# A change to a kernel

A Trainium2 kernel in raw Bass. Each change is traced through the code before it is run; then its result is given, and at the end why.

## The inputs

From the reference program:

~~~python
kernel_name = 'mk_flamingo_gated_d2_seqx_r4_6a0ac6'
~~~

The reference program's inputs, by name, type and shape:

~~~text
x: float32 [8, 512, 256]
ctx_1024: float32 [8, 512, 256]
mask_Bx1xS2_if1: int32 [8, 1, 512]
g_xattn: float32 [2]
g_ffn: float32 [2]
L0_xattn_wq: float32 [256, 256]
L0_xattn_bq: float32 [256]
L0_xattn_wk: float32 [256, 256]
L0_xattn_bk: float32 [256]
L0_xattn_wv: float32 [256, 256]
L0_xattn_bv: float32 [256]
L0_xattn_wo: float32 [256, 256]
L0_xattn_bo: float32 [256]
L0_ffn_wg: float32 [256, 8]
L0_ffn_fc1_w: float32 [8, 1024, 256]
L0_ffn_fc1_b: float32 [8, 1024]
L0_ffn_fc2_w: float32 [8, 1024, 256]
L0_ffn_fc2_b: float32 [8, 256]
L0_ffn_ln_gamma: float32 [256]
L0_ffn_ln_beta: float32 [256]
L1_xattn_q_map: float32 [256, 256]
L1_xattn_k_map: float32 [256, 256]
L1_xattn_v_map: float32 [256, 256]
L1_xattn_output_map: float32 [256, 256]
L1_ffn_weight: float32 [256, 256]
L1_ffn_bias: float32 [256]
~~~

## The kernel

This version passes the check below. Parts that the changes do not touch are left out, as marked.

~~~python
from contextlib import ExitStack
import concourse.bass as bass
from concourse import mybir
F32 = mybir.dt.float32
BF16 = mybir.dt.bfloat16
F32R = mybir.dt.float32r
I32 = mybir.dt.int32
U32 = mybir.dt.uint32
ACT = mybir.ActivationFunctionType
ALU = mybir.AluOpType
AX = mybir.AxisListType
ds = bass.ds
P = 128
B, SEQ, D = 8, 512, 256
TPB = SEQ // P
NT = B * TPB
N = B * SEQ
KD = D // P
H, DH = 16, 16
G, HG = 4, 4
# ... lines 21 to 34 left out
FP8_MAX = 448.0
# ... lines 36 to 39 left out
def need(e, sem, value):
    if not isinstance(value, int) or value > 0:
        e.wait_ge(sem, value)
def rounds(e, lag, lead=0):
    def run(body):
        first, last = (lag + 3) // 2, (B - lead) // 2
# ... lines 46 to 68 left out
class Chain:
    def __init__(self, sem, per=0):
        self.sem, self.per, self.base, self.k = sem, per, 0, 0
    def begin(self, i):
        self.i, self.k = i, 0
    def end(self):
        assert self.k == self.per, (self.sem, self.k, self.per)
    def did(self, ins):
        ins.then_inc(self.sem, 1)
        self.k += 1
        return self.k
    def wait(self, eng, k=None):
        k = self.k if k is None else k
        need(eng, self.sem, self.i * self.per + k)
def build(nc, a, out, stop=99):
    ctx = ExitStack()
    with ctx:
        S = Shared()
        S.nc, S.a, S.out, S.w = nc, a, out, {}
        S.sem = lambda name: ctx.enter_context(nc.semaphore(name))
        S.stage_sems, S.sems_ctx = [], ExitStack()
        S.gates = S.sem("gates")
        def sb(name, shape, dt=F32):
            return ctx.enter_context(nc.sbuf_tensor(name, shape, dt))
# ... lines 93 to 95 left out
        S.X = sb("X", [P, NT, D])
        S.BIG = sb("BIG", [P, NT, D])
        S.ident = sb("ident", [P, P])
        S.identb = sb("identb", [P, P], BF16)
        S.onesb = sb("onesb", [P, P], BF16)
        S.triu = sb("triu", [P, P], BF16)
        S.onesrow = sb("onesrow", [1, P])
        S.rank8 = sb("rank8", [P, E])
        S.half = sb("half", [P, TPB])
        S.tg = sb("tg", [P, 4])
        for w in ("wq0", "wk0", "wv0", "wo0", "wq1", "wk1", "wv1", "wo1"):
# ... lines 107 to 112 left out
        S.b1T = sb("b1T", [P, E * KF])
        S.idx = sb("idx", [P, 2, NT])
        S.gate = sb("gate", [P, 2, NT])
        S.logit = sb("logit", [P, NT, E])
        S.onehot = sb("onehot", [P, 2 * E, NT], BF16)
# ... lines 118 to 123 stand in the diff
        S.extra = [dram(f"extra{l}", (6, N), BF16) for l in range(2)]
        S.disp = dram("disp", (E * CAP + 2 * N, D))
        S.ybuf = dram("ybuf", (E * CAP + P, D))
        stages = [setup, project, lambda S: attention(S, 0), route, place, experts, combine,
                  lambda S: attention(S, 1), merge, quantise]
        for n, stage in enumerate(stages):
# ... lines 130 to 132 left out
def scope(S, n):
    ctx = ExitStack()
    nc = S.nc
    return (ctx, lambda name, shape, dt=F32: ctx.enter_context(nc.sbuf_tensor(f"{n}_{name}", shape, dt)),
            lambda name, shape, dt=F32: ctx.enter_context(nc.psum_tensor(f"{n}_{name}", shape, dt)),
# ... lines 138 to 142 left out
    for sem in S.stage_sems:
        e.sem_clear(sem)
    S.stage_sems = []
def setup(S):
    nc, a = S.nc, S.a
    ctx, sb, ps, sem = scope(S, "s")
    with ctx:
# ... lines 150 to 159 left out
        ld_raw, ld, ld_mask, ld_g = sem("ld_raw"), sem("ld"), sem("ld_mask"), sem("ld_g")
        id0, idd, tr, ev, vc, st = sem("id0"), sem("idd"), sem("tr"), sem("ev"), sem("vc"), sem("st")
        with nc.Block() as block:
            @block.sync
            def _(e):
# ... lines 165 to 171 left out
                for w, src in (("wq1", "L1_xattn_q_map"), ("wk1", "L1_xattn_k_map"),
                               ("wv1", "L1_xattn_v_map"), ("wo1", "L1_xattn_output_map"), ("wg", "L0_ffn_wg")):
                    e.dma_start(S.w[w][:, :, :], a[src].rearrange("(k p) o -> p k o", p=P)).then_inc(ld, 16)
                    n += 1
                for w, src in (("bq", "L0_xattn_bq"), ("bk", "L0_xattn_bk")):
                    e.dma_start(S.w[w][:, :], a[src].rearrange("(k p) -> p k", p=P)).then_inc(ld, 16)
# ... lines 178 to 190 left out
            def _(e):
                e.memset(S.ident[:, :], 0.0).then_inc(id0, 1)
                e.memset(S.onesb[:, :], 1.0).then_inc(id0, 1)
                e.memset(S.half[:, :], -0.5).then_inc(idd, 1)
                e.memset(S.onesrow[:, :], 1.0).then_inc(idd, 1)
                need(e, id0, 2)
                e.affine_select(out=S.ident[:, :], in_=S.ident[:, :], compare_op=ALU.not_equal, fill=1.0,
                                base=0, pattern=[[-1, P]], channel_multiplier=1).then_inc(idd, 1)
                e.affine_select(out=S.triu[:, :], in_=S.onesb[:, :], compare_op=ALU.is_ge, fill=0.0,
                                base=0, pattern=[[1, P]], channel_multiplier=-1).then_inc(idd, 1)
                e.iota(S.rank8[:, :], pattern=[[-1, E]], base=E, channel_multiplier=0,
                       allow_small_or_imprecise_dtypes=True).then_inc(idd, 1)
            @block.tensor
            def _(e):
                need(e, idd, 5)
                need(e, ld_raw, 80)
                for j in range(4):
                    for k in range(KD):
                        for t in range(KD):
                            e.transpose(pw[j][:, k, t, :], raw[j][:, t, k * P:(k + 1) * P], S.ident[:, :]).then_inc(tr, 1)
                e.transpose(pb[:, :], b1raw[:, :], S.ident[0:E * KF, 0:E * KF]).then_inc(tr, 1)
            @block.scalar
            def _(e):
                need(e, ld_g, 32)
                e.activation(S.tg[:, :], gl[:, :], ACT.Tanh).then_inc(ev, 1)
                for j, w in enumerate(("wq0", "wk0", "wv0", "wo0")):
                    need(e, tr, 4 * j + 4)
                    e.activation(S.w[w][:, :, :], pw[j][:, :, :, :], ACT.Copy).then_inc(ev, 1)
                need(e, tr, 17)
                e.activation(S.b1T[:, :], pb[:, :], ACT.Copy).then_inc(ev, 1)
            @block.vector
            def _(e):
                c = Chain(vc)
                c.begin(0)
                c.did(e.memset(mzero[:, :, :], 0.0))
                c.did(e.memset(mone[:, :, :], 1.0))
                need(e, ld_mask, 16)
                c.did(e.tensor_scalar(mf[:, 0, :], mi[:, :], 0.0, -1.0, ALU.not_equal, ALU.add))
                c.wait(e)
                c.did(e.tensor_scalar(mf[:, 1, :], mf[:, 0, :], 1.0e9, None, ALU.mult))
                c.wait(e)
                split3(e, c, mf[:, 1, :], mf[:, 2, :], mparts[:, 0, :], mparts[:, 1, :], mparts[:, 2, :])
                need(e, idd, 5)
                c.did(e.tensor_copy(S.identb[:, :], S.ident[:, :]))
# ... lines 235 to 242 left out
class Norm:
    def __init__(self, S, sb, sem, n="", sets=2):
        self.S, self.sets = S, sets
# ... lines 246 to 251 left out
    def stats(self, e, b, j, src):
        need(e, self.agg, b * TPB)
        gate(self.S, e)
        for t in range(TPB):
            e.bn_stats(self.stats6[:, t, :], src[:, t, :]).then_inc(self.stated, 1)
# ... lines 257 to 260 left out
    def power(self, e, b, j):
        need(e, self.agg, (b + 1) * TPB)
        gate(self.S, e)
        e.tensor_scalar(self.var[j][:, :], self.mv[j][:, :, 1], 1e-5, None, ALU.add).then_inc(self.vard, 1)
        need(e, self.vard, b + 1)
        e.tensor_tensor(self.rstd[j][:, :], self.var[j][:, :], self.S.half[:, :], ALU.pow).then_inc(self.powed, 1)
    def apply(self, e, b, j, src, dst):
        need(e, self.agg, (b + 1) * TPB)
        need(e, self.powed, b + 1)
        for t in range(TPB):
            e.tensor_scalar(dst[:, t, :], src[:, t, :], self.mv[j][:, t, 0:1], self.rstd[j][:, t:t + 1],
                            ALU.subtract, ALU.mult).then_inc(self.normed, 1)
    def wait(self, e, b):
        need(e, self.normed, (b + 1) * TPB)
# ... lines 275 to 281 left out
def project(S):
    nc, a = S.nc, S.a
    ctx, sb, ps, sem = scope(S, "p")
    with ctx:
# ... lines 286 to 293 left out
        jobs = ("k0", "k1", "q0")
        full = {j: sb(f"full_{j}", [P, KD, SEQ]) for j in jobs}
        rest = {j: sb(f"rest_{j}", [P, KD, SEQ]) for j in jobs}
        va = [sb(f"va{l}", [P, TPB, H, VW]) for l in range(2)]
        pT = [ps(f"pT{j}", [P, KD, SEQ]) for j in range(2)]
        pJ = [ps(f"pJ{j}", [P, KD, SEQ]) for j in range(2)]
# ... lines 300 to 302 left out
        vc = sem("vc")
        pj = {j: sem(f"pj_{j}") for j in ("k0", "k1", "q0", "v0", "v1")}
        stp = {j: sem(f"stp_{j}") for j in jobs}
        vev = [sem(f"vev{l}") for l in range(2)]
        kst = {j: sem(f"kst_{j}") for j in ("k0", "k1", "q0", "v0", "v1")}
        FULL, P0, REST, P1, P2 = KD, KD + 1, KD + 2, KD + 3, KD + 4
        dst = {"k0": S.ks[0], "k1": S.ks[1], "q0": S.qs[0]}
# ... lines 310 to 316 stand in the diff
            need(e, mke, b)
            e.dma_start(mi[:, :], a["mask_Bx1xS2_if1"][ds(b, 1), 0, :].broadcast_to([P, SEQ])).then_inc(ld_m, 16)
            need(e, ld_x, 16 * b)
            e.dma_start(S.X[:, ds(b * TPB, TPB), :], a["x"][ds(b, 1), :, :].rearrange("o (t p) c -> p (o t) c", p=P)).then_inc(ld_x, 16)
        def store(e, j, b):
            if isinstance(b, int) and b < 0:
                return
            if j[0] == "v":
                l = int(j[1])
                need(e, vev[l], b + 1)
                e.dma_start(S.vs[l][ds(b * SEQ, SEQ), :].rearrange("(t p) c -> p t c", p=P),
                            va[l][:, :, :, :].rearrange("p t h c -> p t (h c)")).then_inc(kst[j], 16)
            else:
                need(e, stp[j], b * P2 + P2)
                for s in range(3):
                    store_part(e, dst[j], (Q_PLACE if j[0] == "q" else K_PLACE)[s], b, parts[j][:, s, :, :], kst[j])
        with nc.Block() as block:
            @block.sync
            def _(e):
                load(e, 0)
                @loop3(e, B)
                def _(b, last):
                    if not last:
                        load(e, b + 1)
# ... lines 341 to 351 stand in the diff
                    for t in range(KD):
                        for k in range(KD):
                            for pw, px in PASSES:
                                last = e.matmul(out[:, t, :], w[j][pw][:, k, t * P:(t + 1) * P], src[px][:, k, :],
# ... lines 356 to 358 left out
                def values(j, b, src):
                    for t in range(TPB):
                        for k in range(KD):
                            for px, pw in PASSES:
                                last = e.matmul(pV[:, t, :], src[px][:, k, t * P:(t + 1) * P], w[j][pw][:, k, :],
# ... lines 364 to 392 left out
            def _(e):
                @loop(e, B)
                def _(b):
                    nb.power(e, b, 0)
            @block.scalar
            def _(e):
                e.activation(bq4[:, :], S.w["bq"][:, :], ACT.Copy, scale=0.25).then_inc(one, 1)
                need(e, one, 2)
                for n, j in enumerate(raw):
                    e.activation(w[j][HI], raw[j][:, :, :], ACT.Copy).then_inc(whi, 1)
# ... lines 403 to 420 left out
                def _(b, last):
# ... lines 422 to 438 left out
                    for t in range(KD):
                        e.activation(full["q0"][:, t, :], pJ[0][:, t, :], ACT.Identity, bias=bq4[:, t:t + 1],
                                     scale=0.25).then_inc(stp["q0"], 1)
# ... lines 442 to 445 left out
            def _(e):
# ... lines 447 to 469 left out
                def remainder(j, b, first):
# ... lines 471 to 473 left out
                    else:
                        need(e, stp[j], b * P2 + P1)
                        e.tensor_tensor(parts[j][:, 2, :, :], rest[j][:, :, :], parts[j][:, 1, :, :], ALU.subtract).then_inc(stp[j], 1)
                @loop3(e, B)
                def _(b, last):
# ... lines 479 to 482 left out
                    for t in range(KD):
                        e.scalar_tensor_tensor(out=full["k0"][:, t, :], in0=pJ[0][:, t, :], scalar=S.w["bk"][:, t:t + 1],
                                               in1=mb[:, :], op0=ALU.add, op1=ALU.mult).then_inc(stp["k0"], 1)
# ... lines 486 to 489 left out
                    e.tensor_tensor(va[0][:, :, :, 0:DH], pV.rearrange("p t (h c) -> p t h c", h=H),
                                    S.w["bv_b"][:, :].rearrange("p (o h c) -> p o h c", o=1, h=H).broadcast_to([P, TPB, H, DH]),
                                    ALU.add).then_inc(vev[0], 1)
# ... lines 493 to 496 left out
                    e.tensor_tensor(hT[LO][:, :, :], pT[1][:, :, :], hT[HI][:, :, :], ALU.subtract).then_inc(htl, 1)
# ... lines 498 to 507 left out
def attention(S, l):
    nc = S.nc
    ctx, sb, ps, sem = scope(S, f"a{l}")
    SLOTS = 2 * TPB
    NMAX = HG * TPB
    LOADS = 16 * 7
    with ctx:
# ... lines 515 to 518 left out
        nmax = [sb(f"nmax{g}", [P, NMAX]) for g in range(G)]
        nrest = sb("nrest", [P, NMAX])
        nparts = sb("nparts", [P, P], BF16)
        nT = sb("nT", [3 * NMAX, P], BF16)
        osb = sb("osb", [P, SEQ])
        rden = sb("rden", [P, TPB, HG])
        pring = [ps(f"pring{j}", [P, SEQ]) for j in range(3)]
        USES = [("scores", j) for j in range(6)] + ["maxima"] + [("scores", j) for j in range(6, 15)] + [
# ... lines 527 to 536 stand in the diff
        if l == 0:
            zeros, zeroed, cleared = sb("zeros", [P, ZROWS, D]), sem("zeroed"), sem("cleared", keep=True)
        clear, ld_v = sem("clear"), [sem(f"ld_v{g}", keep=True) for g in range(G)]
        ld = [sem(f"ld{g}") for g in range(G)]
        mrow = [sem(f"mrow{g}") for g in range(G)]
        maxed, reduced, cut, nturned, nout = (sem(x) for x in ("maxed", "reduced", "cut", "nturned", "nout"))
        scored, exped, summed, oout, turned, rec, normed = (
            sem(x) for x in ("scored", "exped", "summed", "oout", "turned", "rec", "normed"))
# ... lines 545 to 556 left out
        with nc.Block() as block:
            @block.sync
            def _(e):
                def load(b, g):
                    at = ds(b * SEQ, SEQ)
                    for block, n, q_at, k_at in RUNS:
                        for buf, src, place in ((q, S.qs[l], q_at), (k, S.ks[l], k_at)):
                            e.dma_start(buf[g][block * DH:(block + n) * DH, :, :],
                                        src[g * HG:(g + 1) * HG, place:place + n, :, at].rearrange("h s d t -> (s d) h t")
                                        ).then_inc(ld[g], 16)
                    e.dma_start(k[g][PARTS_ROWS:ALL_ROWS, :, :],
                                S.extra[l][:, at].rearrange("s (o t) -> s o t", o=1).broadcast_to([6, HG, SEQ])
                                ).then_inc(ld[g], 16)
                def maxima(b, g):
                    need(e, nout, b * G + g + 1)
                    for s in range(3):
                        e.dma_start(q[g][MAX_ROWS + s:MAX_ROWS + s + 1, :, :].rearrange("o h (t c) -> o (h t) c", c=P),
                                    nT[s * NMAX:(s + 1) * NMAX, :]).then_inc(mrow[g], 16)
# ... lines 575 to 593 left out
            def _(e):
# ... lines 595 to 599 left out
                def parts(b, g):
# ... lines 601 to 636 left out
            def _(e):
                def bank_free(b, g, first, last, use):
                    u = USES.index(use) - 3
                    while True:
# ... lines 641 to 647 left out
                        n, held = b * G + g, USES[u]
# ... lines 649 to 660 left out
                def max_product(b, g, j, out):
                    h, t = j // TPB, j % TPB
                    e.matmul(out[:, :], q[g][0:MAX_ROWS, h, t * P:(t + 1) * P], k[g][0:MAX_ROWS, h, :],
                             start=True, stop=True).then_inc(maxed, 1)
                def turn_maxima(b, g, early=False):
                    need(e, cut, 4 * (b * G + g) + 5)
                    e.transpose(pturn_n[early], nparts[:, :], S.identb[:, :]).then_inc(nturned, 1)
# ... lines 668 to 682 left out
                def scores(b, g, first, s):
# ... lines 684 to 692 left out
                def body(e, b, g, first, last):
# ... lines 694 to 699 left out
                    def max_ahead(j):
                        if more:
                            bank_free(b, g, first, last, ("scores", j))
                            max_product(b2, g2, j, bank(("scores", j)))
                    for p in range(SLOTS // 2):
# ... lines 705 to 710 left out
                        if p == 1 and not (last and g == G - 1):
                            bank_free(b, g, first, last, "maxima")
                            turn_maxima(*ahead(b, g, 1))
# ... lines 714 to 716 left out
                            turn_outputs(n - 1)
                        scores(b, g, first, 2 * p)
# ... lines 719 to 735 stand in the diff
                need(e, normed, B * G - 1)
                turn_outputs(B * G - 1)
            @block.scalar
            def _(e):
                def take_outputs(n):
                    need(e, summed, (n + 1) * TPB)
                    need(e, turned, n)
                    e.activation(osb[:, :], pout[:, :], ACT.Copy).then_inc(oout, 1)
# ... lines 744 to 753 left out
                groups(body)(e)
                take_outputs(B * G - 1)
# ... lines 756 to 768 stand in the diff
                    need(e, nturned, n + 1)
                    pb, pg = (b, g - 1) if g else (b - 1, G - 1)
                    need(e, mrow[pg], 48 * pb + 48)
                    e.tensor_copy(nT[:, :], pturn_n[early][0:3 * NMAX, :]).then_inc(nout, 1)
                def normalise(b, g):
# ... lines 774 to 776 left out
                    e.reciprocal(rden[:, :, :], turn[:, :, :, DH]).then_inc(rec, 1)
                    need(e, rec, n + 1)
                    e.tensor_tensor(S.BIG[:, ds(b * TPB, TPB), g * HG * DH:(g + 1) * HG * DH].rearrange("p t (h c) -> p t h c", c=DH),
                                    turn[:, :, :, 0:DH],
                                    rden[:, :, :].rearrange("p t (h o) -> p t h o", o=1).broadcast_to([P, TPB, HG, DH]),
                                    ALU.mult).then_inc(normed, 1)
                def body(e, b, g, first, last):
                    ahead2 = None if last and g >= G - 2 else ahead(b, g, 2)
                    if ahead2:
                        reduce(*ahead2, range(0, 6))
                    if not (last and g == G - 1):
                        take_maxima(*ahead(b, g, 1))
                    if ahead2:
                        reduce(*ahead2, range(6, 15))
                    if not first:
# ... lines 792 to 801 stand in the diff
    return ds(b * TPB, TPB)
def turn(e, S, out, src):
    for k in range(KD):
        for t in range(TPB):
            last = e.transpose(out[:, k, t * P:(t + 1) * P], src[:, t, k * P:(k + 1) * P], S.ident[:, :])
# ... lines 807 to 814 left out
def route(S):
    nc = S.nc
    ctx, sb, ps, sem = scope(S, "r")
    with ctx:
# ... lines 819 to 827 left out
        staged, tra, ate, yd, ybd, upd, kept, trh, hte, ld, lkept = (
            sem(x) for x in ("staged", "tra", "ate", "yd", "ybd", "upd", "kept", "trh", "hte", "ld", "lkept"))
        with nc.Block() as block:
            @block.tensor
            def _(e):
# ... lines 833 to 844 left out
                def logits(b):
                    need(e, hte, b + 1)
                    need(e, lkept, b)
                    apply_weight(e, pL, hT, S.w["wg"]).then_inc(ld, 1)
# ... lines 849 to 851 left out
                def _(i, j, k):
                    if inside(i + 1):
                        turn_attention(i + 1)
                    if inside(i - 2):
                        logits(i - 2)
                    if inside(i + 1):
                        output(i + 1)
                    if inside(i - 1):
                        turn_normed(i - 1)
# ... lines 861 to 883 left out
                def _(i, j, k):
                    if inside(i + 1):
                        take_attention(i + 1)
                    if inside(i + 2):
                        stage(i + 2)
                    if inside(i - 1):
                        keep(i - 1)
                        take_normed(i - 1)
            @block.gpsimd
            def _(e):
                @rounds(e, 0)
                def _(b, j, k):
                    nb.power(e, b, j)
# ... lines 897 to 917 left out
def place(S):
    nc = S.nc
    ctx, sb, ps, sem = scope(S, "l")
    SET = 2
    sem = lambda name, keep=True: S.sem(f"l_{name}")
    S.fc = ExpertWeights(S)
    with ctx:
# ... lines 925 to 928 left out
        sel, pos, keep, off, spare, t1, t2, t3, t4 = (sb(x, [P, 2, NT]) for x in (
# ... lines 930 to 936 left out
        mm, sp, vc, exd, chosen, scaled = (sem(x) for x in ("mm", "sp", "vc", "exd", "chosen", "scaled"))
# ... lines 938 to 940 left out
        with nc.Block() as block:
            @block.tensor
            def _(e):
                need(e, chosen, 1)
                flat = S.onehot[:, :, :].rearrange("p e t -> p (e t)")
                e.matmul(pC[:, :, :].rearrange("p e t -> p (e t)"), S.triu[:, :], flat, start=True, stop=True).then_inc(mm, 1)
                e.matmul(pT[:, :, :].rearrange("p e t -> p (e t)"), S.onesb[:, :], flat, start=True, stop=True).then_inc(mm, 1)
                for w in range(S.fc.GROUPS):
                    S.fc.turn_fc1(e, 0, 0, w)
            @block.sync
            def _(e):
                S.fc.load_fc1(e, 0)
                S.fc.load_fc2(e, 0)
                S.fc.load_fc1(e, 1)
                S.fc.load_fc2(e, 1)
            @block.scalar
            def _(e):
                need(e, vc, 2)
                e.activation(ex[:, :, :], less[:, :, :], ACT.Exp).then_inc(exd, 1)
                @loop(e, B // SET)
                def _(i):
                    for j in range(SET):
                        need(e, put[j], 16 * 2 * TPB * i)
                        gate(S, e)
                        e.activation(rows[j][:, :, :], S.BIG[:, ds((i * SET + j) * TPB, TPB), :], ACT.Copy).then_inc(copied[j], 1)
            @block.vector
            def _(e):
# ... lines 968 to 1013 left out
                src = tot
                for n, d in enumerate((1, 2, 4, 8, 16)):
# ... lines 1016 to 1019 left out
                    src = dst
# ... lines 1021 to 1059 left out
                def _(i):
                    for j in range(SET):
                        need(e, put[j], 16 * 2 * TPB * i)
                        e.tensor_copy(at[j][:, :, :], S.row_put[:, :, ds((i * SET + j) * TPB, TPB)]).then_inc(listed[j], 1)
                        if isinstance(i, int) and j == SET - 1:
                            work_ahead()
# ... lines 1066 to 1073 left out
                def _(i):
                    for j in range(SET):
                        need(e, copied[j], i + 1)
                        need(e, listed[j], i + 1)
                        gate(S, e)
                        for kk in range(2):
                            for t in range(TPB):
                                e.indirect_dma_start(S.disp[:, :], bass.IndirectOffsetOnAxis(ap=at[j][:, kk, t:t + 1], axis=0),
                                                     rows[j][:, t, :], None).then_inc(put[j], 16)
# ... lines 1083 to 1085 left out
    S.sems_ctx = ExitStack()
class ExpertWeights:
    GROUPS = 4
    def __init__(self, S):
        self.S, self.ctx = S, ExitStack()
        sb = lambda name, shape, dt=F32: self.ctx.enter_context(S.nc.sbuf_tensor(f"fc_{name}", shape, dt))
        parts = lambda name, shape: [sb(f"{name}_{p}", shape, F32R) for p in ("hi", "lo")]
# ... lines 1093 to 1096 left out
        self.ldw1, self.ldw2, self.trw, self.wte, self.w2e = (
            S.sem(f"fc_{x}") for x in ("ldw1", "ldw2", "trw", "wte", "w2e"))
# ... lines 1099 to 1129 left out
def experts(S):
    nc, a = S.nc, S.a
    ctx, sb, ps, sem = scope(S, "e")
    with ctx:
        parts = lambda name, shape: [sb(f"{name}_{p}", shape, F32R) for p in ("hi", "lo")]
# ... lines 1135 to 1153 left out
                def _(i):
                    body(e, i, False)
# ... lines 1156 to 1278 left out
            def _(e):
                def body(e, i, last):
                    for mi in range(2 * NCH):
                        m = i * 2 * NCH + mi
                        need(e, ye, m + 1)
                        e.dma_start(S.ybuf[ds(m * CHUNK, CHUNK), :].rearrange("(t p) d -> p t d", p=P), y[mi % 2][:, :, :]
                                    ).then_inc(yst[mi % 2], 16)
                pairs(body)(e)
                for j in range(2):
                    need(e, yst[j], 16 * NCH * (E // 2))
    fc.ctx.close()
def combine(S):
    nc = S.nc
    ctx, sb, ps, sem = scope(S, "c")
    with ctx:
# ... lines 1294 to 1302 left out
        parts = sb("parts", [P, 3, KD, SEQ], BF16)
# ... lines 1304 to 1309 left out
        with nc.Block() as block:
# ... lines 1311 to 1330 left out
                def _(i, j, k):
                    nb1.power(e, i, 0)
                    if inside(i + 2):
                        list_rows(i + 2, j, k + 1)
                        gather(j)
                    nb2.power(e, i, j)
            @block.vector
            def _(e):
                @rounds(e, 2)
                def _(i, j, k):
                    b = i
                    if inside(b):
# ... lines 1343 to 1355 left out
                        for t in range(TPB):
                            e.scalar_tensor_tensor(out=r[:, t, :], in0=acc[:, 1, t, :], scalar=nb1.mv[0][:, t, 0:1],
                                                   in1=S.w["gamma_b"][:, :], op0=ALU.subtract, op1=ALU.mult).then_inc(centred, 1)
# ... lines 1359 to 1361 left out
                    if inside(b):
                        need(e, centred, (b + 1) * TPB)
                        need(e, nb1.powed, b + 1)
                        for t in range(TPB):
                            e.scalar_tensor_tensor(out=x[:, t, :], in0=r[:, t, :], scalar=nb1.rstd[0][:, t:t + 1], in1=x[:, t, :],
                                                   op0=ALU.mult, op1=ALU.add).then_inc(upd, 1)
                    if inside(i - 2):
                        need(e, cutq, (i - 2) * P2 + P0)
                        e.tensor_tensor(rest[:, :, :], full[:, :, :], parts[:, 0, :, :], ALU.subtract).then_inc(cutq, 1)
# ... lines 1371 to 1373 left out
                    if inside(i - 2):
                        need(e, cutq, (i - 2) * P2 + P1)
                        e.tensor_tensor(parts[:, 2, :, :], rest[:, :, :], parts[:, 1, :, :], ALU.subtract).then_inc(cutq, 1)
            @block.tensor
            def _(e):
                @loop(e, B)
                def _(b):
                    nb2.wait(e, b)
                    need(e, hte, b)
                    turn(e, S, pH, hn).then_inc(trh, 1)
                    need(e, hte, b + 1)
                    need(e, cutq, (b - 1) * P2 + FULL)
                    for t in range(KD):
                        for k in range(KD):
                            last = e.matmul(pQ[:, t, :], S.w["wq1"][:, k, t * P:(t + 1) * P], hT[:, k, :],
                                            start=(k == 0), stop=(k == KD - 1))
                    last.then_inc(qd, 1)
            @block.scalar
            def _(e):
                @loop(e, B)
                def _(b):
                    need(e, trh, b + 1)
                    need(e, qd, b)
                    e.activation(hT[:, :, :], pH[:, :, :], ACT.Copy).then_inc(hte, 1)
                    need(e, qd, b + 1)
                    need(e, cutq, b * P2)
                    e.activation(full[:, :, :], pQ[:, :, :], ACT.Copy, scale=0.25).then_inc(cutq, 1)
                    need(e, cutq, b * P2 + FULL)
                    need(e, qst, 96 * b)
                    e.activation(parts[:, 0, :, :], full[:, :, :], ACT.Copy).then_inc(cutq, 1)
                    need(e, cutq, b * P2 + REST)
                    e.activation(parts[:, 1, :, :], rest[:, :, :], ACT.Copy).then_inc(cutq, 1)
            @block.sync
            def _(e):
                @loop(e, B)
                def _(b):
                    need(e, cutq, (b + 1) * P2)
# ... lines 1411 to 1416 stand in the diff
    with ctx:
        att = sb("att", [P, TPB, D])
        attT = sb("attT", [P, KD, SEQ])
        nb = Norm(S, sb, sem)
# ... lines 1421 to 1427 stand in the diff
                    need(e, staged, b + 1)
                    need(e, ate, b)
                    turn(e, S, pA, att).then_inc(tra, 1)
                turn_attention(0)
                @rounds(e, 0, 1)
                def _(b, j, k):
                    if inside(b + 1):
                        turn_attention(b + 1)
# ... lines 1436 to 1441 stand in the diff
                    need(e, tra, b)
                    gate(S, e)
                    e.activation(att[:, :, :], S.BIG[:, tiles(b), :], ACT.Copy).then_inc(staged, 1)
                stage(0)
                @rounds(e, 0, 1)
                def _(b, j, k):
                    need(e, tra, b + 1)
                    need(e, yd, b)
# ... lines 1450 to 1462 stand in the diff
                        x = S.X[:, tiles(i), :]
                        need(e, yd, i + 1)
                        e.scalar_tensor_tensor(out=x, in0=pY[:, :, :], scalar=S.tg[:, 1:2], in1=x, op0=ALU.mult,
                                               op1=ALU.add).then_inc(upd, 1)
                        need(e, upd, i + 1)
                        nb.stats(e, i, j, x)
                    if inside(i - 1):
                        b = i - 1
                        need(e, staged, b + 1)
                        nb.apply(e, b, 1 - j, S.X[:, tiles(b), :], S.BIG[:, tiles(b), :])
                        nb.wait(e, b)
                        e.tensor_reduce(S.amax[:, ds(b, 1)], S.BIG[:, tiles(b), :], AX.XY, ALU.max,
                                        apply_absolute_value=True).then_inc(maxed, 1)
# ... lines 1476 to 1511 stand in the diff
                        need(e, fin, i * 4 + 2 * j + 2)
                        e.dma_start(S.out[ds(i * 2 + j, 1), :, :].rearrange("o (t p) d -> p (o t) d", p=P),
                                    o[j][:, :, :]).then_inc(st[j], 16)
                for j in range(2):
# ... lines 1516 to 1522 stand in the diff
                    for j in range(2):
                        need(e, sc[j], i * ROUNDED + MASKED)
                        gate(S, e)
# ... lines 1526 to 1536 stand in the diff
                    e.activation(v[j][:, :, :], S.BIG[:, tiles(b), :], ACT.Copy, scale=scale[:, 0:1]).then_inc(sc[j], 1)
# ... lines 1538 to 1540 left out
                def _(b, j, i):
                    if inside(b):
                        need(e, trv, b + 1)
                        need(e, yd, b)
                        e.activation(vqT[:, :, :], pV[:, :, :], ACT.Copy).then_inc(vte, 1)
                    if inside(b + 2):
# ... lines 1547 to 1558 stand in the diff
                        b = i * 2 + j
                        need(e, sc[j], (i + 1) * ROUNDED)
                        need(e, vte, b)
                        for k in range(KD):
                            for t in range(TPB):
                                last = e.transpose(pV[:, k, t * P:(t + 1) * P], vq[j][:, t, k * P:(k + 1) * P], S.identb[:, :])
                        last.then_inc(trv, 1)
                        need(e, vte, b + 1)
                        need(e, fin, i * 4)
                        apply_weight(e, pY[j], vqT, wqT).then_inc(yd, 1)
            @block.vector
            def _(e):
# ... lines 1571 to 1578 stand in the diff
                c.did(e.reciprocal(rec[:, :], amc[:, :]))
                c.wait(e)
                c.did(e.tensor_scalar(scale[:, :], rec[:, :], FP8_MAX, None, ALU.mult))
# ... lines 1582 to 1598 stand in the diff
                def output(b, i, j):
                    need(e, yd, b + 1)
                    need(e, st[j], 16 * i)
                    need(e, fin, b * 2)
                    for t in range(TPB):
                        ins = e.scalar_tensor_tensor(out=t1[:, t, :], in0=pY[j][:, t, :], scalar=inv[:, 0:1],
                                                     in1=S.w["fb_b"][:, :], op0=ALU.mult, op1=ALU.add)
                    ins.then_inc(fin, 1)
                    need(e, fin, b * 2 + 1)
                    e.scalar_tensor_tensor(out=o[j][:, :, :], in0=t1[:, :, :], scalar=S.tg[:, 3:4],
                                           in1=S.X[:, tiles(b), :], op0=ALU.mult, op1=ALU.add).then_inc(fin, 1)
                exponents(0, 0)
                @rounds(e, 1, 1)
                def _(b, j, i):
                    if inside(b + 1):
                        exponents(i + j, 1 - j)
                    if inside(b):
                        need(e, sc[j], i * ROUNDED + ADDED)
                        need(e, trv, b)
                        e.tensor_tensor(big[j][:, :, :], v[j][:, :, :], m[j][:, :, :], ALU.add).then_inc(sc[j], 1)
                        need(e, sc[j], i * ROUNDED + MADE)
                        e.tensor_tensor(vq[j][:, :, :], big[j][:, :, :], m[j][:, :, :], ALU.subtract).then_inc(sc[j], 1)
                    if inside(b - 1):
                        output(b - 1, i + j - 1, 1 - j)
# ... lines 1623 to 1641 left out
~~~

## The check

Each version is built for the chip and then run in the instruction-level simulator with its race detector on. The run must end, and the outputs must be finite and agree with the reference within bounds. A version can fail by a data race, a semaphore race, a deadlock, NaN or inf, wrong values, a read of memory that it has not written, or a refusal by the build. The simulator fills memory that was never written with NaN and refuses most reads of bytes that still belong to an earlier tile.

## Change 1, to the kernel above

~~~diff
--- before.py
+++ after.py
@@ -118,6 +118,7 @@
         S.row_put = sb("row_put", [P, 2, NT], I32)
         S.row_get = sb("row_get", [P, 2, NT], I32)
         S.amax = sb("amax", [P, B])
+        S.wrscale = sb("wrscale", [P, 1])
         S.qs = [dram(f"qs{l}", (H, 3, DH, N), BF16) for l in range(2)]
         S.ks = [dram(f"ks{l}", (H, 3, DH, N), BF16) for l in range(2)]
         S.vs = [dram(f"vs{l}", (N, H * VW)) for l in range(2)]
@@ -310,7 +311,7 @@
         raw = {"k0": S.w["wk0"], "v0": S.w["wv0"], "k1": S.w["wk1"], "v1": S.w["wv1"], "q0": S.w["wq0"]}
         w = {j: [sb(f"w_{j}_{p}", [P, KD, D], F32R)[:, :, :] for p in ("hi", "lo")] for j in raw}
         whi, wlo = sem("whi"), sem("wlo")
-        parts = {j: sb(f"parts_{j}", [P, 3, KD, SEQ], BF16) for j in jobs}
+        parts = {j: sb(f"parts_{j}", [P, 3, KD, SEQ], BF16) for j in ("k0", "k1", "q0")}
         def load(e, b):
             need(e, trc, b)
             e.dma_start(cin[:, :, :], a["ctx_1024"][ds(b, 1), :, :].rearrange("o (t p) c -> p (o t) c", p=P)).then_inc(ld_c, 16)
@@ -341,11 +342,10 @@
                     for j, by in (("v0", 0), ("q0", 1), ("k0", 0), ("v1", 0), ("k1", 0)):
                         store(e, j, b - by)
                 store(e, "q0", B - 1)
-                for j in ("k0", "k1"):
-                    need(e, kst[j], 96 * B)
+                need(e, kst["k0"], 96 * B)
                 for j in ("v0", "v1"):
                     need(e, kst[j], 16 * B)
-                S.stored = [(kst["q0"], 96)]
+                S.stored = [(kst["q0"], 96), (kst["k1"], 96)]
             @block.tensor
             def _(e):
                 def product(j, b, src, out):
@@ -527,10 +527,11 @@
             "outputs", ("scores", 15)]
         assert len(USES) == NMAX + 2 and len(USES) % 3 == 0
         bank = lambda use: pring[USES.index(use) % 3]
-        early_bank = lambda j: pring[j % 2]
+        EARLY = [(0, j) for j in range(NMAX)] + [(1, j) for j in range(6)] + ["maxima"] + [
+            (1, j) for j in range(6, NMAX)]
         pturn = bank("outputs")[:, :].rearrange("p (t c) -> p t c", c=P)
         pturn_n = {early: ring[:, 0:P // 2].bitcast(BF16)[0:P, :]
-                   for early, ring in ((False, bank("maxima")), (True, pring[2]))}
+                   for early, ring in ((False, bank("maxima")), (True, pring[EARLY.index("maxima") % 3]))}
         pscore = [ps(f"pscore{j}", [P, 2, SEQ]) for j in range(2)]
         pout = ps("pout", [P, SEQ])
         ld_ones = [sem(f"ld_ones{g}") for g in range(G)]
@@ -719,17 +720,20 @@
                         max_ahead(4 * p + 3)
                         scores(b, g, first, 2 * p + 1)
                 need(e, clear, 1)
-                for g in range(G):
-                    if g < 2:
+                for u, use in enumerate(EARLY):
+                    if u >= 3:
+                        held = EARLY[u - 3]
+                        need(e, *((nout, 1) if held == "maxima" else (reduced, held[0] * NMAX + held[1] + 1)))
+                    if use == "maxima":
+                        turn_maxima(0, 0, early=True)
+                        continue
+                    g, j = use
+                    if j == 0:
                         need(e, ld[g], LOADS)
+                        need(e, ld_ones[g], 16)
+                    max_product(0, g, j, pring[u % 3])
+                for g in (2, 3):
                     need(e, ld_ones[g], 16)
-                    if g >= 2:
-                        continue
-                    for j in range(NMAX):
-                        need(e, reduced, g * NMAX + j - 1)
-                        max_product(0, g, j, early_bank(j))
-                    if g == 0:
-                        turn_maxima(0, 0, early=True)
                 groups(body)(e)
                 for t in (TPB - 2, TPB - 1):
                     values(B - 1, G - 1, t)
@@ -756,13 +760,13 @@
             @block.vector
             def _(e):
                 e.memset(pout[:, :], 0.0).then_inc(clear, 1)
-                def reduce(b, g, js, bank_of=lambda j: bank(("scores", j))):
+                def reduce(b, g, js, early=False):
                     n = b * G + g
                     for j in js:
                         if j == 0:
                             need(e, cut, 4 * n - 11)
                         need(e, maxed, n * NMAX + j + 1)
-                        e.tensor_reduce(nmax[g][:, j:j + 1], bank_of(j)[:, :], AX.X, ALU.max,
+                        e.tensor_reduce(nmax[g][:, j:j + 1], (pring[EARLY.index((g, j)) % 3] if early else bank(("scores", j)))[:, :], AX.X, ALU.max,
                                         negate=True).then_inc(reduced, 1)
                 def take_maxima(b, g, early=False):
                     n = b * G + g
@@ -792,10 +796,10 @@
                         normalise(*((b, g - 1) if g else (b - 1, G - 1)))
                     if ahead2:
                         reduce(*ahead2, range(15, NMAX))
-                reduce(0, 0, range(NMAX), early_bank)
-                reduce(0, 1, range(2), early_bank)
+                reduce(0, 0, range(NMAX), early=True)
+                reduce(0, 1, range(6), early=True)
                 take_maxima(0, 0, early=True)
-                reduce(0, 1, range(2, NMAX), early_bank)
+                reduce(0, 1, range(6, NMAX), early=True)
                 groups(body)(e)
                 normalise(B - 1, G - 1)
 def tiles(b):
@@ -1411,6 +1415,13 @@
                     for s in range(3):
                         store_part(e, S.qs[1], Q_PLACE[s], b, parts[:, s, :, :], qst)
                 S.stored = [(qst, 96)]
+EXP_BITS = 0x7F800000
+def mask_exponent(e, out, src):
+    return e.tensor_scalar(out.bitcast(I32), src.bitcast(I32), EXP_BITS, None, ALU.bitwise_and)
+def make_m(e, out, src):
+    return e.tensor_scalar(out, src, 2.0 ** -6, 1.5 * 2.0 ** 20, ALU.max, ALU.mult)
+def quantised_weight(S):
+    return S.w["wk0"][:, 0, :].bitcast(BF16).rearrange("p (k o) -> p k o", k=KD)
 def merge(S):
     nc = S.nc
     ctx, sb, ps, sem = scope(S, "m")
@@ -1421,7 +1432,18 @@
         pA = ps("pA", [P, KD, SEQ])
         pY = ps("pY", [P, TPB, D])
         staged, tra, ate, yd, upd, maxed = (sem(x) for x in ("staged", "tra", "ate", "yd", "upd", "maxed"))
+        w = S.w["wq0"]
+        wmax, wmaxg, wmaxc, wrec, wscale = (sb(x, [P, 1]) for x in ("wmax", "wmaxg", "wmaxc", "wrec", "wscale"))
+        wv, we, wm, wa = (sb(x, [P, KD, D]) for x in ("wv", "we", "wm", "wa"))
+        wq = sb("wq", [P, KD, D], BF16)
+        pW = ps("pW", [P, KD, D], BF16)
+        ldw, wred, wvc, wtr, wte = (sem(x) for x in ("ldw", "wred", "wvc", "wtr", "wte"))
+        W_STEPS = 10
         with nc.Block() as block:
+            @block.sync
+            def _(e):
+                e.dma_start(w[:, :, :], S.a["L1_ffn_weight"].rearrange("(t p) c -> p t c", p=P)).then_inc(ldw, 16)
+                need(e, ldw, 16)
             @block.tensor
             def _(e):
                 def turn_attention(b):
@@ -1436,6 +1458,11 @@
                     need(e, ate, b + 1)
                     need(e, upd, b)
                     apply_weight(e, pY, attT, S.w["wo1"]).then_inc(yd, 1)
+                need(e, wvc, W_STEPS)
+                for k in range(KD):
+                    for t in range(KD):
+                        last = e.transpose(pW[:, k, t * P:(t + 1) * P], wq[:, t, k * P:(k + 1) * P], S.identb[:, :])
+                last.then_inc(wtr, 1)
             @block.scalar
             def _(e):
                 def stage(b):
@@ -1450,13 +1477,39 @@
                     e.activation(attT[:, :, :], pA[:, :, :], ACT.Copy).then_inc(ate, 1)
                     if inside(b + 1):
                         stage(b + 1)
+                need(e, wtr, 1)
+                e.activation(quantised_weight(S), pW[:, :, :], ACT.Copy).then_inc(wte, 1)
             @block.gpsimd
             def _(e):
+                need(e, wvc, 1)
+                e.partition_all_reduce(wmaxg[:, :], wmax[:, :], P, bass.bass_isa.ReduceOp.max).then_inc(wred, 1)
                 @rounds(e, 0)
                 def _(b, j, k):
                     nb.power(e, b, j)
             @block.vector
             def _(e):
+                c = Chain(wvc)
+                c.begin(0)
+                need(e, ldw, 16)
+                c.did(e.tensor_reduce(wmax[:, :], w[:, :, :], AX.XY, ALU.max, apply_absolute_value=True))
+                need(e, wred, 1)
+                c.did(e.tensor_scalar(wmaxc[:, :], wmaxg[:, :], 1e-12, None, ALU.max))
+                c.wait(e)
+                c.did(e.reciprocal(wrec[:, :], wmaxc[:, :]))
+                c.wait(e)
+                c.did(e.tensor_scalar(wscale[:, :], wrec[:, :], FP8_MAX, None, ALU.mult))
+                c.wait(e)
+                c.did(e.reciprocal(S.wrscale[:, :], wscale[:, :]))
+                c.did(e.tensor_scalar(wv[:, :, :], w[:, :, :], wscale[:, 0:1], None, ALU.mult))
+                c.wait(e)
+                c.did(mask_exponent(e, we[:, :, :], wv[:, :, :]))
+                c.wait(e)
+                c.did(make_m(e, wm[:, :, :], we[:, :, :]))
+                c.wait(e)
+                c.did(e.tensor_tensor(wa[:, :, :], wv[:, :, :], wm[:, :, :], ALU.add))
+                c.wait(e)
+                c.did(e.tensor_tensor(wq[:, :, :], wa[:, :, :], wm[:, :, :], ALU.subtract))
+                assert c.k == W_STEPS
                 @rounds(e, 1)
                 def _(i, j, k):
                     if inside(i):
@@ -1476,36 +1529,27 @@
 def quantise(S):
     nc, a = S.nc, S.a
     ctx, sb, ps, sem = scope(S, "q")
-    EXP_BITS = 0x7F800000
     with ctx:
-        w = sb("w", [P, KD, D])
-        am, amg, amc, rec, scale, rscale = (sb(x, [P, 2]) for x in ("am", "amg", "amc", "rec", "scale", "rscale"))
+        am, amg, amc, rec, scale, rscale = (sb(x, [P, 1]) for x in ("am", "amg", "amc", "rec", "scale", "rscale"))
         inv = sb("inv", [P, 1])
         v = [sb(f"v{j}", [P, TPB, D]) for j in range(2)]
         m = [sb(f"m{j}", [P, TPB, D]) for j in range(2)]
         big = [sb(f"big{j}", [P, TPB, D]) for j in range(2)]
         vq = [sb(f"vq{j}", [P, TPB, D], BF16) for j in range(2)]
-        wq = sb("wq", [P, KD, D], BF16)
-        wqT = sb("wqT", [P, KD, D], BF16)
+        wqT = quantised_weight(S)
         vqT = sb("vqT", [P, KD, SEQ], BF16)
         t1 = sb("t1", [P, TPB, D])
         o = [sb(f"o{j}", [P, TPB, D]) for j in range(2)]
-        pW = ps("pW", [P, KD, D], BF16)
         pV = ps("pV", [P, KD, SEQ], BF16)
         pY = [ps(f"pY{j}", [P, TPB, D]) for j in range(2)]
-        ldw, vc, red, wsc, wtr, wte = (sem(x) for x in ("ldw", "vc", "red", "wsc", "wtr", "wte"))
+        vc, red = sem("vc"), sem("red")
         sc = [sem(f"sc{j}") for j in range(2)]
         trv, vte, yd, fin = sem("trv"), sem("vte"), sem("yd"), sem("fin")
         st = [sem(f"st{j}") for j in range(2)]
         SCALED, MASKED, ADDED, MADE, ROUNDED = 1, 2, 3, 4, 5
-        def mask_exponent(e, out, src):
-            return e.tensor_scalar(out.bitcast(I32), src.bitcast(I32), EXP_BITS, None, ALU.bitwise_and)
-        def make_m(e, out, src):
-            return e.tensor_scalar(out, src, 2.0 ** -6, 1.5 * 2.0 ** 20, ALU.max, ALU.mult)
         with nc.Block() as block:
             @block.sync
             def _(e):
-                e.dma_start(w[:, :, :], a["L1_ffn_weight"].rearrange("(t p) c -> p t c", p=P)).then_inc(ldw, 16)
                 @loop(e, B // 2)
                 def _(i):
                     for j in range(2):
@@ -1516,7 +1560,7 @@
                     need(e, st[j], 16 * (B // 2))
             @block.gpsimd
             def _(e):
-                need(e, vc, 2)
+                need(e, vc, 1)
                 e.partition_all_reduce(amg[:, :], am[:, :], P, bass.bass_isa.ReduceOp.max).then_inc(red, 1)
                 @loop(e, B // 2)
                 def _(i):
@@ -1526,11 +1570,7 @@
                         make_m(e, m[j][:, :, :], m[j][:, :, :]).then_inc(sc[j], 1)
             @block.scalar
             def _(e):
-                need(e, vc, 6)
-                e.activation(v[1][:, 0:KD, :], w[:, :, :], ACT.Copy, scale=scale[:, 1:2]).then_inc(wsc, 1)
-                need(e, wtr, 1)
-                e.activation(wqT[:, :, :], pW[:, :, :], ACT.Copy).then_inc(wte, 1)
-                need(e, wsc, 5)
+                need(e, vc, 4)
                 def scaled(b, i, j):
                     need(e, sc[j], i * ROUNDED)
                     gate(S, e)
@@ -1547,12 +1587,6 @@
                         scaled(b + 2, i + 1, j)
             @block.tensor
             def _(e):
-                need(e, wsc, 5)
-                for k in range(KD):
-                    for t in range(KD):
-                        last = e.transpose(pW[:, k, t * P:(t + 1) * P], wq[:, t, k * P:(k + 1) * P], S.identb[:, :])
-                last.then_inc(wtr, 1)
-                need(e, wte, 1)
                 @loop(e, B // 2)
                 def _(i):
                     for j in range(2):
@@ -1571,8 +1605,6 @@
                 c = Chain(vc)
                 c.begin(0)
                 c.did(e.tensor_reduce(am[:, 0:1], S.amax[:, :], AX.X, ALU.max))
-                need(e, ldw, 16)
-                c.did(e.tensor_reduce(am[:, 1:2], w[:, :, :], AX.XY, ALU.max, apply_absolute_value=True))
                 need(e, red, 1)
                 c.did(e.tensor_scalar(amc[:, :], amg[:, :], 1e-12, None, ALU.max))
                 c.wait(e)
@@ -1582,17 +1614,8 @@
                 c.wait(e)
                 c.did(e.reciprocal(rscale[:, :], scale[:, :]))
                 c.wait(e)
-                c.did(e.tensor_tensor(inv[:, :], rscale[:, 0:1], rscale[:, 1:2], ALU.mult))
-                need(e, wsc, 1)
-                mask_exponent(e, big[1][:, 0:KD, :], v[1][:, 0:KD, :]).then_inc(wsc, 1)
-                need(e, wsc, 2)
-                make_m(e, m[1][:, 0:KD, :], big[1][:, 0:KD, :]).then_inc(wsc, 1)
-                need(e, wsc, 3)
-                e.tensor_tensor(t1[:, 0:KD, :], v[1][:, 0:KD, :], m[1][:, 0:KD, :], ALU.add).then_inc(wsc, 1)
-                need(e, wsc, 4)
-                e.tensor_tensor(wq[:, :, :], t1[:, 0:KD, :], m[1][:, 0:KD, :], ALU.subtract).then_inc(wsc, 1)
-                c.wait(e)
-                need(e, wsc, 5)
+                c.did(e.tensor_tensor(inv[:, :], rscale[:, :], S.wrscale[:, :], ALU.mult))
+                c.wait(e)
                 def exponents(i, j):
                     need(e, sc[j], i * ROUNDED + SCALED)
                     mask_exponent(e, m[j][:, :, :], v[j][:, :, :]).then_inc(sc[j], 1)
~~~

### Trace

1. The diff in order.
- Persistent SBUF gains `S.wrscale` [P,1].
- `project`: the `parts` dictionary gets an explicit key tuple. The closing wait on `kst["k1"]` goes, and `(kst["k1"], 96)` joins `S.stored`.
- `attention`: `early_bank` becomes the `EARLY` list, rotating over three `pring` banks. The early `pturn_n` bank, the PE prologue and the Vector prologue follow it.
- Module level: `EXP_BITS`, `mask_exponent`, `make_m`, `quantised_weight` (a bf16 view of `S.w["wk0"]`).
- `merge`: the weight is loaded into `S.w["wq0"]`, reduced, scaled, rounded, turned through `pW`, and written to the view. New semaphores are `ldw, wred, wvc, wtr, wte`.
- `quantise`: the weight path, `wsc`, `wtr`, `wte` and `pW` go; the two-column statistics become one column; `inv` uses `S.wrscale`.

2. `parts`. `jobs = ("k0", "k1", "q0")`, so the explicit tuple gives the same buffers in the same order. Nothing moves.

3. `S.stored`. Each image of k1 posts 96, since the removed wait was `96 * B` with B = 8. The entry (sem, 96) therefore has the right unit. Could attention 1 read `S.ks[1]` too early? That depends on attention 0 consuming every entry up to 768. The consuming lines are left out; the value is a list of pairs, and q0 already goes that way. Could the last k1 store still be reading `parts_k1` when attention 0 writes those bytes? Image 7 of k1 is issued before `store(e, "q0", B - 1)`, and `parts_k1` lies 6144 B below `parts_q0`. The attention footprint, including `ZROWS`, is not printed. This cannot be closed; it remains a risk and not a finding.

4. `EARLY` positions. There are 16 entries for group 0, six for group 1, "maxima" at u = 22, and ten more at u = 23 to 32. 22 % 3 = 1, so the early turn uses `pring[1]`.
- u = 3, use (0,3): held (0,0), waits `reduced` 1; bank 0 is free.
- u = 16, use (1,0): held (0,13), waits 14. It also waits `ld[1]` and `ld_ones[1]`.
- u = 22: held (1,3), waits 20, then `cut` 5.
- u = 23: held (1,4), waits 21. u = 24: held (1,5), waits 22.
- u = 25, use (1,7), bank 1: held "maxima", waits `nout` 1.
- u = 32: held (1,12), waits 29; bank 2.

Each wait names exactly the last reader of that bank.

5. Vector side. It reduces (0,0) 0..15 and (0,1) 0..5, then runs `take_maxima`, then reduces 6..15. `maxed` rises in PE issue order: (1,j) is number 16+j+1 and the turn does not count in it, which matches `n * NMAX + j + 1`. Does a cycle form at the turn? PE at u = 22 needs `reduced` 20 and `cut` 5. Vector reaches 22 reductions without the turn, because `need(e, cut, 4 * n - 11)` is negative for n = 1. The cut needs group 0's maxima. Vector then waits `nturned` 1, which PE supplies. `mrow[3]` is waited at 48 * (-1) + 48 = 0, which is skipped. PE can run two products past the turn and then waits `nout`, which Vector supplies. No cycle.

6. Hand-over to the steady ring. The last holders are (1,13) on bank 0, (1,14) on bank 1 and (1,15) on bank 2, reduced at counts 30, 31 and 32. The interior of `bank_free` is left out. Before the change, bank 0 held (1,14) until 31 and bank 1 held (1,15) until 32. PE therefore had to be ordered after 31 before scores 0 on bank 0, and after 32 before scores 1 on bank 1. Those unchanged orders cover the new needs of 30 and 31. Bank 2 now needs 32 before scores 2. The generic holder three back from index 2 is `("scores", 15)` of the previous lookahead, count 32, and scores 1 comes earlier on the PE queue with 32 already met. Closed.

7. `ld_ones` for groups 2 and 3 is still waited by the two-trip loop before `groups(body)`; 0 and 1 are waited at j == 0. Transpose and product never share a bank at one time, so the clearing of written bits by the turn touches no open sum.

8. The `wq0` and `wk0` bytes. Printed readers are `raw` in `project`; attention, route and combine use the extra parts, `wo*`, `wg` and `wq1`. The DMA in `merge` lands long after project. `S.w["wk0"][:, 0, :]` is 256 fp32, which gives 512 bf16, viewed as 2 x 256: the old `wqT` shape. It is 1024 B inside the 2048 B tensor.

9. The `wvc` chain: reduce 1, clamp 2, `wrec` 3, `wscale` 4, `wrscale` 5, `wv` 6, `we` 7, `wm` 8, `wa` 9, `wq` 10; `W_STEPS` is 10. Is each same-engine read held? The Trainium skill's Vector page says the drain does not protect a read-after-write. `wmaxc` is waited at 2, `wrec` at 3, `wscale` at 4 before both of its readers, `wv` at 6, `we` at 7, `wm` at 8, `wa` at 9. `wmaxg` is guarded by `wred` 1, and Pool reads `wmax` after `wvc` 1. All held.

10. Engine order in `merge`. Vector finishes the chain before its rounds. Pool does the all-reduce first, then `power`, whose first `agg` comes after the chain. PE waits `wvc` 10 only after its rounds, then raises `wtr`; Scalar waits `wtr` after its own rounds. None of the rounds needs PE's tail. No cycle.

11. PSUM in `merge`: `pA` 4096 B, `pY` 4096 B, `pW` 1024 B, so 5 banks of 8. Four bf16 128-column transposes write unit-step even runs, legal by the PSUM page, and ACT may read bf16. Pool touches only SBUF here. SBUF growth is four 2048 B tensors plus 1024 B and five small [P,1] ones in a stage with few buffers; a full total cannot be formed.

12. `wte` is never waited, and `quantise` PE reads the view without a wait on it. Does anything order it? `S.amax` is written as the last Vector instruction of `merge`, its `maxed` has no waiter, and `quantise` reads it at once with no semaphore. For `S.amax`, written and read by Vector, that correctness can only come from the block end, and the ACT write to `wk0`, read by PE, crosses the same boundary and likely rests on it too. `S.wrscale` does also.

13. `quantise` counts: `am` 1, `amc` 2, `rec` 3, `scale` 4, `rscale` 5, `inv` 6. Pool waits 1, Scalar waits 4, and `inv` is waited at 6 before `output`. No surviving line waits `wsc`, `wtr`, `wte` or `ldw`. `scale[:, 0:1]` is still in bounds for [P,1]. PE's first transposes wait `sc[j]`. The removed use of `v[1]`, `big[1]`, `m[1]` and `t1` as scratch takes its hazards with it.

14. Values. The scale is still 448 / max(absmax, 1e-12), followed by the same mask, the same magic constant, and add and subtract. The multiply moves from ACT to Vector, both fp32. `inv` is the same product of reciprocals.

15. Weighing. No printed line breaks. The riskiest new access is PE's first steady product into bank 2 over (1,15); it closes by the wait for 32 reductions derived in step 6. What stays open is the tail of the k1 store against attention's buffers, where a race would appear if the footprints meet. The forecast is a pass.

Verdict before the run: it passes the check (chance of passing: 77 in 100).

### Result

The version passed the check.

## Why change 1 passed

A near version failed with a data race:

~~~text
RaceCondition: Single-core race (core 0)
READ(a0_q0) without proper synchronization with prior op WRITE(a0_q0) that updates a0_ld_ones0 to 16, but this READ only waited on a0_ld_ones0 >= 0. The prior op is SDMA packets on HWDGE queue of SP (qSPDynamicHW) engines 0,1,2 (#215 on engine 0).
Prior Instruction I-1091 :  SP DMACopy out=[dt.bfloat16@a0_q0_set+196608:[[2048, 3], [512, 4], [1, 512]]] in=[dt.bfloat16@extra0_set+12288:[[4096, 3], [0, 4], [1, 512]]] queue=qSPDynamicHW mode=Copy oob_is_err=True cce_op=AluOpType.bypass single_packet=False ant_dge_precooked=True  update:S[a0_ld_ones0]+=16
[cut]
~~~

From that version to this one:

~~~diff
--- before.py
+++ after.py
@@ -731,6 +731,7 @@
                     if j == 0:
                         need(e, ld[g], LOADS)
+                        need(e, ld_ones[g], 16)
                     max_product(0, g, j, pring[u % 3])
-                for g in range(G):
+                for g in (2, 3):
                     need(e, ld_ones[g], 16)
                 groups(body)(e)
~~~

The easiest break was in the first early products. `max_product` reads `q[g][0:MAX_ROWS, ...]`, whose bytes come from DMAs counted on two semaphores: `ld[g]` (LOADS = 112) and `ld_ones[g]` (16). The rewritten prologue has to wait for both before u = 0, use (0,0), and u = 16, use (1,0). This version does so at `if j == 0:` with `need(e, ld_ones[g], 16)`. It leaves only `for g in (2, 3):` for afterwards.

The near version lacked that line and waited in `for g in range(G):` after all 33 entries of `EARLY`. Its message reports a READ of `a0_q0` that had waited only on `a0_ld_ones0 >= 0`, against the SP DMACopy I-1091 that raises it to 16. The reading instruction is not named; it is likely an early `max_product` of group 0. Group 1 had the same gap (not run).

The race itself comes from the message. The Trainium skill's DMA page gives the rule behind it: only a DMA's full 16 means its data has landed, and completion is not FIFO per issuing engine. The `ld[0]` wait counts other DMAs, not the one that writes the ones rows, and could not cover them here. The pass says nothing about a chip.

The trace in hindsight. The forecast was right. Step 7 decided it with "0 and 1 are waited at j == 0", the very line the near version lacks, though step 15 ranked a different access as riskiest. Step 4 is false at "u = 25, use (1,7)": `EARLY` has (1,6) at 23 and (1,7) at 24, so u = 25 is (1,8); its bank 1 and wait `nout` 1 are right. The other counts recompute. Step 6, and the closing line in step 15, rest on the left-out inside of `bank_free` and on inference from the earlier version. Step 12 infers the block-end ordering. For this run the pass settles step 3's doubt about the last k1 store, the ring hand-over and the SBUF fit.

To carry over. When a prologue of early products is rewritten as one schedule over several groups, check that each group's first read still follows the wait for every load semaphore of its operands, the separate ones-row load included.
